# A change to a kernel

A Trainium2 kernel in Tile. Each change is traced through the code before it is run; then its result is given, and at the end why.

## The reference

~~~python
import numpy as np
import jax
import jax.numpy as jnp
def _softmax(x, axis=-1):
    return jax.nn.softmax(x, axis=axis)
def _gelu(x):
    return jax.nn.gelu(x, approximate=True)
def _silu(x):
    return jax.nn.silu(x)
def _sigmoid(x):
    return jax.nn.sigmoid(x)
def _layernorm(x, axis=-1, eps=1e-05):
    m = jnp.mean(x, axis=axis, keepdims=True)
    v = jnp.var(x, axis=axis, keepdims=True)
    return (x - m) / jnp.sqrt(v + eps)
def _scatter_add(tgt, idx, src, axis=0):
    return tgt.at[idx].add(src)
def _segment_sum(src, seg, n):
    return jax.ops.segment_sum(src, seg, n)
kernel_name = 'mk_xattn_seq_d1_seqx_r2_d3dc25'
def setup_inputs(seed: int=0):
    np.random.seed(seed)
    _w = jnp.asarray
    def _rec_inputs():
        import jax
        import jax.numpy as jnp
        _rk = jax.random.key(seed)
        x = -0.0003929 + 0.9999 * jax.random.normal(jax.random.fold_in(_rk, 1), (8, 512, 1024), jnp.float32)
        _lenS = 512 - jax.random.randint(jax.random.fold_in(_rk, 7), (8,), 0, max(1, 512 // 4) + 1, jnp.int32)
        _lenS2 = 512 - jax.random.randint(jax.random.fold_in(_rk, 8), (8,), 0, max(1, 512 // 4) + 1, jnp.int32)
        _ctx_2048P = jax.random.normal(jax.random.fold_in(_rk, 11), (8, 16, 1024), jnp.float32)
        _ctx_2048c = jax.random.dirichlet(jax.random.fold_in(_rk, 511), 0.3 * jnp.ones((16,), jnp.float32), (8, 512))
        _ctx_2048t = jnp.einsum('bsk,bkd->bsd', _ctx_2048c, _ctx_2048P)
        _ctx_2048t = _ctx_2048t * jax.lax.rsqrt(jnp.mean(jnp.square(_ctx_2048t)) + 1e-12) * 0.953939
        ctx_2048 = 2.81802e-05 + 1.00001 * (_ctx_2048t + 0.3 * jax.random.normal(jax.random.fold_in(_rk, 611), (8, 512, 1024), jnp.float32))
        return (x, ctx_2048)
    x, ctx_2048 = _rec_inputs()
    def _L0_xattn_setup():
        import jax, jax.numpy as jnp
        import numpy as np
        B, C1, C2, N = (8, 512, 512, 1024)
        D = C2 // 8
        key = jax.random.key(seed)
        ks = jax.random.split(key, 8)
        s1 = 1.0 / np.sqrt(C1)
        s2 = 1.0 / np.sqrt(C2)
        return {'x1': jax.random.normal(ks[0], (B, C1, N), jnp.float32), 'x2': jax.random.normal(ks[1], (B, C2, N), jnp.float32), 'Wq': jax.random.uniform(ks[2], (D, C1), jnp.float32, -s1, s1), 'bq': jax.random.uniform(ks[3], (D,), jnp.float32, -s1, s1), 'Wk': jax.random.uniform(ks[4], (D, C2), jnp.float32, -s2, s2), 'bk': jax.random.uniform(ks[5], (D,), jnp.float32, -s2, s2), 'Wv': jax.random.uniform(ks[6], (C1, C2), jnp.float32, -s2, s2), 'bv': jax.random.uniform(ks[7], (C1,), jnp.float32, -s2, s2)}
    _L0_xattn_all = _L0_xattn_setup()
    _L0_xattn_in = {k: v for k, v in _L0_xattn_all.items() if k in ('Wq', 'bq', 'Wk', 'bk', 'Wv', 'bv')}
    del _L0_xattn_all
    return {'x': x, 'ctx_2048': ctx_2048, 'L0_xattn_Wq': _L0_xattn_in['Wq'], 'L0_xattn_bq': _L0_xattn_in['bq'], 'L0_xattn_Wk': _L0_xattn_in['Wk'], 'L0_xattn_bk': _L0_xattn_in['bk'], 'L0_xattn_Wv': _L0_xattn_in['Wv'], 'L0_xattn_bv': _L0_xattn_in['bv']}
def reference(x, ctx_2048, L0_xattn_Wq, L0_xattn_bq, L0_xattn_Wk, L0_xattn_bk, L0_xattn_Wv, L0_xattn_bv):
    import jax
    import jax.numpy as jnp
    def _L0_xattn_ref(x1, x2, Wq, bq, Wk, bk, Wv, bv):
        import jax, jax.numpy as jnp
        import numpy as np
        B, C1, C2, N = (8, 512, 512, 1024)
        D = C2 // 8
        q = jnp.einsum('bcn,dc->bnd', x1, Wq) + bq
        k = jnp.einsum('bcn,dc->bdn', x2, Wk) + bk[:, None]
        v = jnp.einsum('bcn,dc->bdn', x2, Wv) + bv[:, None]
        attn = jax.nn.softmax(jnp.einsum('bnd,bdm->bnm', q, k), axis=2)
        attn_out = jnp.einsum('bcm,bnm->bcn', v, attn)
        return attn_out + x1
    x = _L0_xattn_ref(x, ctx_2048, L0_xattn_Wq, L0_xattn_bq, L0_xattn_Wk, L0_xattn_bk, L0_xattn_Wv, L0_xattn_bv)
    return x
_drawn_inputs = setup_inputs
def setup_inputs(seed=0):
    import zlib
    import numpy as np
    out = dict(_drawn_inputs(seed))
    spreads = {}
    factors = {'L0_xattn_bq': 2.746, 'L0_xattn_bk': 8.0}
    for name, (base, spread) in spreads.items():
        noise = np.random.default_rng([zlib.crc32(name.encode()), seed]).standard_normal(out[name].shape)
        drawn = base * np.exp(spread * noise) if base else spread * noise
        out[name] = jnp.asarray(drawn.astype(out[name].dtype))
    for name, factor in factors.items():
        out[name] = (out[name] * factor).astype(out[name].dtype)
    return out
~~~

## The kernel

This version passes the check below. Parts that the changes do not touch are left out, as marked.

~~~python
from contextlib import ExitStack
import concourse.bass as bass
import concourse.tile as tile
from concourse import mybir
from concourse.bass import ts
from concourse.bass_isa import ReduceOp
from concourse._compat import with_exitstack
F32 = mybir.dt.float32
AF = mybir.ActivationFunctionType
ALU = mybir.AluOpType
@with_exitstack
def kernel_body(
# ... lines 13 to 22 left out
):
    nc = tc.nc
    P = 128
    B, C, N = x1.shape
    D = 64
    CT = C // P
    H = 512
    MH = N // P // 2
# ... lines 31 to 33 left out
    sb = ctx.enter_context(tc.tile_pool(name="sb", bufs=1))
# ... lines 35 to 47 left out
    w = {
        k: const.tile([P, 2, C // 2], F32, name=f"w_{k}")
        for k in ("11", "12", "21", "22", "S1", "S2", "S4")
# ... lines 51 to 55 left out
    def left_sums(a, *ks):
        for k in ks:
            if k == "S3":
                nc.vector.tensor_tensor(a["21"], a["11"], a["21"], ALU.subtract)
                a["S3"] = a["21"]
            elif k == "S4":
                nc.vector.tensor_tensor(a[k], a["12"], a["S2"], ALU.subtract)
            else:
                x, y = {"S1": ("21", "22"), "S2": ("11", "S1")}[k]
                nc.vector.tensor_tensor(a[k], a[x], a[y], ALU.subtract)
    def value_sums(*ks):
        for k in ks:
            out, x, y, op = {
                "S1": ("S1", "21", "22", ALU.add),
                "S2": ("S2", "S1", "11", ALU.subtract),
                "S3": ("21", "11", "21", ALU.subtract),
                "S4": ("S4", "12", "S2", ALU.subtract),
# ... lines 73 to 75 left out
    class Batch:
        def __init__(self, b):
            self.b = b
            self.a, self.e, self.t, self.y, self.o = {}, {}, {}, {}, {}
            self.mx, self.top, self.den, self.few, self.rden, self.row = {}, {}, {}, {}, {}, {}
            self.tmp, self.bank = {}, {}
            self.inner = {}
            self.six = 2 <= b < B - 1
            self.three = 2 <= b < B - 2
            self.lent = b == B - 2 and not self.six
# ... lines 86 to 101 left out
    def copied_s4(s):
        s.a["S4"] = sb.tile([P, MH, C // 2], F32, tag="aS4", name=f"aS4_{s.b}")
        nc.scalar.mul(s.a["S4"], s.a["S2"], -1.0)
    def add_s4(s):
        nc.gpsimd.dma_start(s.a["S4"], x2T[s.b, 0, 1], accum_op=ALU.add)
# ... lines 107 to 109 left out
    def end_s1(s):
        nc.gpsimd.dma_start(s.a["S1"], x2T[s.b, 1, 0], accum_op=ALU.add)
# ... lines 112 to 117 left out
    def add_11(s, k):
        nc.gpsimd.dma_start(s.a[k], x2T[s.b, 0, 0], accum_op=ALU.add)
# ... lines 120 to 150 left out
    def scores(s, h, i, bank=None, parts=(slice(0, 512),)):
        if i == 0:
            s.e[h] = sb.tile([P, 2, MH, H], F32, tag=f"e{h}", name=f"e_{s.b}_{h}")
        e = s.e[h]
        name = f"{s.b}_{h}_{i}"
        ps = [
            ps_a.tile([P, H], F32, tag=f"{bank}{g}", name=f"ps_s{bank}{g}_{name}")
            if bank else ps_s.tile([P, H], F32, tag="s", name=f"ps_s{g}_{name}")
            for g in range(2)
        ]
        def score(n):
            for g, r in ((0, lo), (1, hi)):
                nc.tensor.matmul(
                    ps[g][:, n], s.k[r, ts(i, P)], s.q[r, ts(h, H)][:, n], start=True, stop=True
                )
        for n in parts:
            score(n)
        def copy(*halves):
            for g in halves or range(2):
                nc.scalar.copy(e[:, g, i, :], ps[g])
        copy.ps, copy.score = ps, score
        return copy
    def fold(s, h, i, kind, op):
        e = s.e[h]
        if i == 1:
            tag = "r" if (kind, s.b, h) == ("sum", 0, 0) else "fold"
            s.mx[h] = sb.tile([P, 2, H], F32, tag=tag, name=f"{kind}_{s.b}_{h}")
        f = s.mx[h]
        nc.vector.tensor_tensor(f, e[:, :, 0, :] if i == 1 else f, e[:, :, i, :], op)
    def folds(s, h, kind, op, to=MH):
        for i in range(1, to):
            fold(s, h, i, kind, op)
# ... lines 183 to 186 left out
    def highest(s, h, halves=True):
        if halves:
            fold_halves(s, h, ALU.max)
        s.top[h] = sb.tile([P, H], F32, tag="top", name=f"top_{s.b}_{h}", bufs=2)
        nc.gpsimd.partition_all_reduce(s.top[h], s.mx[h][:, 0, :], P, ReduceOp.max)
# ... lines 192 to 194 left out
    def total_0(s):
        s.mx[0] = f = sb.tile([P, 2, H], F32, tag="fold", name=f"sum_{s.b}_0")
# ... lines 197 to 205 left out
    def sum_1(s):
        t = s.t["T3"]
        s.mx[1] = sb.tile([P, 2, H], F32, tag="fold", name=f"sum_{s.b}_1")
# ... lines 209 to 215 left out
        nc.gpsimd.partition_all_reduce(s.den[h], s.mx[h][:, 0, :], P, ReduceOp.add)
        s.few[h] = sb.tile([P, H // P], F32, tag="few", name=f"few_{s.b}_{h}", bufs=2)
        nc.gpsimd.dma_start(
            s.few[h], s.den[h][0:1, :].rearrange("o (p f) -> o p f", p=P)
        )
    def invert(s, h):
        few = s.few[h]
        s.row[h] = row = dram.tile([1, H], F32, tag="row", name=f"row_{s.b}_{h}")
        to = row.rearrange("o (p f) -> (o p) f", p=P)
        if h == 0 and s.b > 1:
            nc.vector.tensor_tensor(few[:, 0, :], few[:, 0, :], few[:, 1, :], ALU.add)
            to = row.rearrange("o (z p f) -> (o p) z f", z=2, p=D)
        nc.vector.reciprocal(few, few)
        nc.gpsimd.dma_start(to, few)
    def spread(s, h):
        s.rden[h] = s.den[h]
        queue = nc.sync if s.b >= B - 2 else nc.gpsimd
        queue.dma_start(s.rden[h], s.row[h].broadcast_to([P, H]))
    def shares(s, h):
        invert(s, h)
        spread(s, h)
    def first_exponentials(s, g, i):
        e = s.e[0][:, g, i, :]
        nc.vector.tensor_tensor(e, e, s.top[0], ALU.subtract)
        nc.scalar.activation(e, e, AF.Exp)
    def lower(s, h, i):
        e = s.e[h][:, :, i, :]
        top = s.top[h].unsqueeze(1).to_broadcast([P, 2, H])
        nc.vector.tensor_tensor(e, e, top, ALU.subtract)
    def turn_top(s):
        nc.scalar.mul(s.top[0], s.top[0], -1.0)
    def lower_late(s):
        top = s.top[0].unsqueeze(1).to_broadcast([P, 2, H])
        nc.gpsimd.dma_start(s.e[0][:, :, 3, :], top, accum_op=ALU.add)
    def copy_22(s, j):
        if j == 0:
            s.y["22"] = sb.tile([P, 2, H], F32, tag="y22", name=f"y22_{s.b}")
        nc.scalar.copy(s.y["22"][:, j, :], s.bank["a", j])
    def lowers(s, h, of, to):
        for i in range(of, to):
            lower(s, h, i)
            yield
    def exponential(s, h, i):
        e = s.e[h][:, :, i, :]
        nc.scalar.activation(e, e, AF.Exp)
    def exponentials(s, h, i):
        lower(s, h, i)
        exponential(s, h, i)
    def right_sums(t, k):
        x, y, op = {
            "T1": ("12", "11", ALU.subtract),
            "T2": ("T1", "22", ALU.add),
            "T3": ("22", "12", ALU.add),
            "T2 of T3": ("T3", "11", ALU.subtract),
        }[k]
        nc.vector.tensor_tensor(t[k[:2]], t[x], t[y], op)
    def open_t(s):
# ... lines 273 to 276 left out
        s.t["T3"] = s.t["12"]
    def copy_t4(s, parts=(0, 2)):
        if parts[0] == 0:
            s.t["T4"] = sb.tile([P, MH, H], F32, tag="eT4", name=f"eT4_{s.b}")
        t4 = s.t["T4"]
        for i in parts:
            nc.scalar.mul(t4[:, i : i + 2, :], s.t["21"][:, i : i + 2, :], -1.0)
    def add_t4(s):
        t4 = s.t["T4"]
        for i in (0, 2):
            nc.gpsimd.dma_start(t4[:, i : i + 2, :], s.t["T2"][:, i : i + 2, :], accum_op=ALU.add)
    def begin_t1(s, i):
        nc.scalar.mul(s.t["T1"][:, i : i + 2, :], s.t["22"][:, i : i + 2, :], -1.0)
    def end_t1(s):
        for i in (0, 2):
            nc.gpsimd.dma_start(
                s.t["T1"][:, i : i + 2, :], s.t["T2"][:, i : i + 2, :], accum_op=ALU.add
            )
    def sum_t3(s, i):
        t3 = s.t["T3"][:, i : i + 2, :]
        nc.gpsimd.dma_start(t3, s.t["22"][:, i : i + 2, :], accum_op=ALU.add)
    def copy_u6(s, j):
        if j == 0:
            s.tmp[6] = sb.tile([P, 2, H], F32, tag="u6", name=f"uy6_{s.b}")
# ... lines 301 to 307 stand in the diff
        for k, i in order if s.b == 0 else sorted(order):
            right_sums({n: v[:, i : i + 2, :] for n, v in s.t.items()}, k)
    def half_sums(s, part, *ks):
        for k in ks:
            right_sums({n: v[:, part, :] for n, v in s.t.items()}, k)
    def parts_6(s, k0):
        def part(j, k):
            nc.tensor.matmul(
                s.bank["a", j], s.a["S2"][:, k, ts(j, P)], s.t["T2"][:, k, :], start=False, stop=False, skip_group_check=True
            )
        if k0 == 0:
            for k in range(2):
                for j in range(2):
                    part(j, k)
            return
        s.tmp[6] = sb.tile([P, 2, H], F32, tag="u6", name=f"uy6_{s.b}")
        for j in range(2):
            for k in (k0, k0 + 1):
                part(j, k)
            nc.scalar.copy(s.tmp[6][:, j, :], s.bank["a", j])
    def keys_parts(s):
        ps = ps_s.tile([P, H], F32, tag="s", name=f"ps_k_{s.b}")
# ... lines 330 to 339 left out
    def sum_y(s, k):
        y = s.y
        if k == "T2":
            for n in ("T1", "T2", "T4"):
                y[n] = sb.tile([P, 2, H], F32, tag=f"y{n}", name=f"y{n}_{s.b}")
            nc.vector.tensor_tensor(y["T2"], y["11"], y["T3"], ALU.add)
        else:
            nc.vector.tensor_tensor(y[k], y["22" if k == "T1" else "21"], y["T2"], ALU.subtract)
# ... lines 348 to 351 left out
    MULT = {
# ... lines 353 to 355 left out
        7: ("S3", "T3", "c", True),
        5: ("S1", "T1", "a", False),
        3: ("S4", "22", "a", False),
        4: ("22", "T4", "c", False),
    }
    def o_bank(s, bank):
        return {"a": "c", "c": "a"}[bank] if s.b == B - 1 else bank
    def multiply(s, stage, i, left, right, n_k, hook=None, rows=range(2)):
# ... lines 364 to 369 left out
        for j in rows:
# ... lines 371 to 384 left out
            if i in (1, 6, 5):
                if j == 0:
                    s.tmp[i] = sb.tile([P, 2, H], F32, tag=f"u{i}", name=f"u{stage}{i}_{s.b}")
                nc.scalar.copy(s.tmp[i][:, j, :], ps)
# ... lines 389 to 399 left out
    LEFT = (
        ("S3", "11", "21", ALU.subtract),
        ("S2", "S3", "22", ALU.subtract),
        ("S1", "21", "22", ALU.add),
        ("S4", "12", "S2", ALU.add),
    )
    def weave(*streams):
        streams = list(streams)
        while streams:
            for stream in list(streams):
                if next(stream, "end") == "end":
                    streams.remove(stream)
# ... lines 412 to 418 left out
    LEFT_SUM = (
        ("S3", "21", "11", ALU.subtract),
        ("S2", "22", "S3", ALU.subtract),
        ("S1", "21", "22", ALU.subtract),
        ("S4", "12", "S2", ALU.subtract),
    )
    def left_stream(s, i, x, tag):
        v = {f"{p + 1}{q + 1}": x[:, ts(q, MH // 2), ts(p, P)] for p in range(2) for q in range(2)}
        sums = sb.tile([P, 4, MH // 2, P], F32, tag=tag, name=f"aI{i}_{s.b}")
        s.inner[i] = v
        for z, (k, x, y, op) in enumerate(LEFT_SUM if i in (1, 2) else LEFT):
            v[k] = sums[:, z]
            nc.vector.tensor_tensor(v[k], v[x], v[y], op)
            yield
    def inner_left(s, i, x, tag):
        weave(left_stream(s, i, x, tag))
    def right_stream(s, i, x, *tags):
# ... lines 436 to 442 left out
        if i in (1, 2):
            for z, k in enumerate(("T1", "T2", "T4", "T3")):
                v[k] = sums[z // last][:, z % last]
            s.inner[i, "t"], s.inner[i, "m"] = v, sums[-1][:, last - 2 : last]
            sums_t = (
                ("T1", "12", "11", ALU.subtract),
                ("T3", "22", "12", ALU.add),
                ("T2", "T3", "11", ALU.subtract),
                ("T4", "21", "T2", ALU.subtract),
# ... lines 452 to 458 left out
        nc.vector.tensor_tensor(
            both, part[:, :, :, 1, :], part[:, 0].rearrange("p k r n -> p r k n"), ALU.subtract
        )
        s.inner[i, "t"] = v | {"T1": both[:, 0], "T3": both[:, 1], "T2": t2, "T4": t4}
        yield
        nc.vector.tensor_tensor(t2, both[:, 0], v["22"], ALU.subtract)
# ... lines 465 to 467 left out
    def inner_right(s, i, x, *tags):
        weave(right_stream(s, i, x, *tags))
# ... lines 470 to 483 left out
    def inner_parts(s, i):
        ks = ("third", "chain") if i in ((1, 6, 7) if s.six else (2, 7)) else ("chain", "third")
        of = {k: ps_s.tile([P, H], F32, tag="s", name=f"ps_i{i}{k}_{s.b}")[:, left] for k in ks}
        return of["chain"], of["third"]
# ... lines 488 to 499 left out
    def multiply_573(s):
        s.inner["o7"], s.inner["o3"] = inner_w["o7"], inner_w["o3"]
        a = [ps_a.tile([P, H], F32, tag=f"a{j}", name=f"ps_oa{j}_{s.b}_7") for j in range(2)]
        chain, third = inner_parts(s, "o7")
# ... lines 504 to 506 left out
        v = sb.tile([P, H], F32, tag="top", name=f"vo73_{s.b}", bufs=2)
        v7, v3, copy = v[:, left], v[:, right], nc.scalar.copy
        u5 = s.tmp[5] = sb.tile([P, 2, H], F32, tag="u5", name=f"uo5_{s.b}")
        a0, a1, d0, d1 = ([x[:, left], x[:, right]] for x in (*a, *d))
        steps = {
            (7, 1): (chain, True, [(a0[0], chain)]),
            (7, 7): (third, True, [(v7, third)]),
# ... lines 514 to 582 left out
    def copy_o6(s):
        s.tmp[6] = sb.tile([P, 2, H], F32, tag="u6", name=f"uo6_{s.b}")
        for j in (1, 0):
            nc.scalar.copy(s.tmp[6][:, j, :], s.bank["a", j])
# ... lines 587 to 590 left out
    def multiply_all_573(s, hook):
# ... lines 592 to 594 left out
        v = sb.tile([P, H], F32, tag="top", name=f"vo73_{s.b}", bufs=2)
        v7, v3 = v[:, left], v[:, right]
        u3 = s.tmp[3] = sb.tile([P, 2, H], F32, tag="r", name=f"uo3_{s.b}")
        inner_product(s, "o3", 1, chain_3, True, u3[:, 0, left])
        inner_product(s, "o3", 7, s.third, False, v3)
        inner_product(s, "o6", 3, a0[:, right], False)
        chain, third = inner_parts(s, "o7")
        copy(third, s.v6o)
# ... lines 603 to 605 left out
        u5 = s.tmp[5] = sb.tile([P, 2, H], F32, tag="u5", name=f"uo5_{s.b}")
        steps = {
            (7, 1): (chain, True, [c0[:, left]]),
            (7, 7): (third, False, [v7]),
# ... lines 610 to 637 left out
    def multiply_57(s, hook):
# ... lines 639 to 642 left out
        chain, third = inner_parts(s, "o7")
        if s.one:
            v = sb.tile([P, H], F32, tag="top", name=f"vo7_{s.b}", bufs=2)[:, left]
        else:
            v = sb.tile([P, 2, H], F32, tag="aI3", name=f"vo7_{s.b}")[:, 0, left]
        s.tmp[5] = sb.tile([P, 2, H], F32, tag="u5", name=f"uo5_{s.b}")
        def plain(i, j, *ks):
            ps, (ka, kb) = s.bank[on, j], (("S1", "T1"), ("S4", "22"))[i == 3]
# ... lines 651 to 659 left out
            if i == 5 and 1 in ks:
                nc.scalar.copy(s.tmp[5][:, j, :], ps)
        plain(5, 0, 0, 1)
        inner_product(s, "o7", 1, chain, True, b0[:, left])
        inner_product(s, "o7", 7, third, True, v)
# ... lines 665 to 681 left out
    def multiply_seeded(s, i, v_tag, hooks={}, bank=None):
        bank = bank or MULT[i][2]
        def fresh(j):
            s.bank[bank, j] = ps = ps_a.tile(
                [P, H], F32, tag=f"{bank}{j}", name=f"ps_y{bank}{j}_{s.b}_{i}"
            )
            return ps
        b0 = fresh(0)
        if s.six and i == 2:
            chain = ps_s.tile([P, H], F32, tag="s", name=f"ps_i{i}chain_{s.b}")[:, left]
            third = s.third
        else:
            chain, third = s.parts if s.six and i == 6 else inner_parts(s, i)
        if s.six and i == 1:
            s.third = third
            v = s.v1 = sb.tile([P, H // 2], F32, tag="v1", name=f"v1_{s.b}")
        elif v_tag == "top" or s.b == B - 1 and v_tag == "r":
            v = sb.tile([P, H], F32, tag="top", name=f"v{i}_{s.b}", bufs=2)[:, left]
        else:
            v = sb.tile([P, 2, H], F32, tag=v_tag, name=f"v{i}_{s.b}")[:, 0, left]
        seeded = s.six and i in (2, 6, 5)
        if seeded and i == 5:
            nc.scalar.copy(third, s.v6)
        def step(z, ps, opens, out=None, of=None):
            inner_product(s, i, z, ps, opens)
            if out is not None:
                nc.scalar.copy(out, of)
            if z in hooks:
                hooks[z]()
        step(1, chain, True, b0[:, left], chain)
        step(7, third, not seeded, v, third)
        if s.six and i == 6:
            s.v6 = v
        b1 = fresh(1)
        step(6, chain, False, b1[:, left], chain)
        step(2, b0[:, left], False)
        step(5, chain, False, b0[:, right], chain)
        step(4, b1[:, left], False, b1[:, right], chain)
        step(3, b0[:, right], False)
        def complete(b1=b1):
            b = b1.rearrange("p (a n) -> p a n", a=2)
            nc.vector.tensor_tensor(b, b, v.unsqueeze(1).to_broadcast([P, 2, H // 2]), ALU.add)
        return complete
# ... lines 725 to 727 left out
    ORDER41 = (
        (4, 1), ("o1", 7), ("o1", 1), (4, 7), (4, 6), ("o1", 6), (4, 2),
        ("o1", 2), ("o1", 4), ("o1", 5), (4, 5), ("o1", 3), (4, 4), (4, 3),
    )
    ORDER41_6 = (
        (4, 1), (4, 7), (4, 6), (4, 2, 0), ("o1", 7), ("o1", 1), (4, 2, 1), (4, 5, 0),
        ("o1", 6), ("o1", 2), (4, 5, 1), ("o1", 4), ("o1", 5), (4, 4), ("o1", 3), (4, 3),
    )
    ORDER41_7 = (
        (4, 1), (4, 7), ("o1", 7), ("o1", 1), (4, 6), ("o1", 6), ("o1", 2),
        (4, 2), (4, 5), ("o1", 4), ("o1", 5), (4, 4), ("o1", 3), (4, 3),
# ... lines 739 to 742 left out
    def multiply_41(s, hook=None):
        s.inner["o1"] = inner_w["o1"]
        last = s.b == B - 1
        *inner, four0, four1 = (
            ps_s.tile([P, H], F32, tag="s", name=f"ps_i4{k}_{s.b}")
            for k in (() if last else ("third", "chain") if s.three else ("chain", "third")) + ("b0", "b1")
# ... lines 749 to 759 left out
        if last:
            v = sb.tile([P, H], F32, tag="top", name=f"v41_{s.b}", bufs=2)
# ... lines 762 to 773 left out
        else:
            chain, third = inner[0][:, left], inner[1][:, left]
            seeded = s.six and s.b < B - 2
            if seeded:
                nc.scalar.mul(third, s.v6, -1.0)
            steps = {
                (4, 1): (chain, True, [(f0[0], chain)]),
                (4, 7): (third, not seeded, [(v4, third)]),
# ... lines 782 to 784 left out
        steps |= {
# ... lines 786 to 788 left out
            ("o1", 7): (c1[1], True, []),
            ("o1", 1): (c1[0], False, [(c0[0], c1[0]), (v1, c1[1])]),
            ("o1", 6): (c1[0], False, [(c1[1], c1[0])]),
            ("o1", 2): (c0[0], False, []),
            ("o1", 4): (c1[0], False, []),
            ("o1", 5): (c1[1], False, [(c0[1], c1[1])]),
            ("o1", 3): (c0[1], False, []),
# ... lines 796 to 804 left out
        order = (ORDER41_6, ORDER41_7)[s.b - B + 2] if s.b >= B - 2 else ORDER41_3 if s.three else ORDER41
        for i, z, *ks in order:
# ... lines 807 to 813 left out
            elif (i, z) == ("o6", 7):
                s.third = third_6 = ps_s.tile([P, H], F32, tag="s", name=f"ps_io6third_{s.b}")[:, left]
                s.v6o = sb.tile([P, H // 2], F32, tag="aI3", name=f"vo6_{s.b}")
# ... lines 817 to 833 left out
            if (i, z) == ("o1", 3):
# ... lines 835 to 844 left out
        if s.six and not seeded:
            nc.vector.tensor_tensor(v4, v4, s.v6, ALU.subtract)
        complete(four1, v4)
    def join_67(s):
        nc.vector.tensor_tensor(s.tmp[6], s.tmp[6], s.tmp[7], ALU.add)
    def join_61(s):
        s.tmp[6] = sb.tile([P, 2, H], F32, tag="u6", name=f"uy6_{s.b}")
        for j in range(2):
            nc.vector.tensor_tensor(s.tmp[6][:, j, :], s.bank["a", j], s.tmp[1][:, j, :], ALU.add)
    def copy_7(s, j):
        if j == 0:
            s.tmp[7] = sb.tile([P, 2, H], F32, tag="u1", name=f"uy7_{s.b}")
        nc.scalar.mul(s.tmp[7][:, j, :], s.bank["c", j], -1.0)
    def evict_t3(s):
        s.y["T3"] = y = sb.tile([P, 2, H], F32, tag="y12", name=f"yT3_{s.b}")
        for j in range(2):
            nc.vector.tensor_tensor(
                y[:, j, :], s.tmp[7][:, j, :], s.bank["c", j], ALU.subtract
            )
    def scale_y(s, *ks):
        for k in ks:
            rden = s.rden[k in ("T3", "22")].unsqueeze(1).to_broadcast([P, 2, H])
            nc.vector.tensor_tensor(s.y[k], s.y[k], rden, ALU.mult)
    RESULT = {"11": ("c", 1), "22": ("c", 5), "12": ("a", None), "21": ("c", 6)}
    def evict_y(s, k):
        bank, add = RESULT[k]
# ... lines 871 to 875 left out
        for j in (1, 0) if bank == "four" and not s.three else range(2):
            if k == "21":
                nc.vector.tensor_tensor(y[:, j, :], s.tmp[add][:, j, :], s.bank[bank, j], ALU.subtract)
            else:
                nc.vector.tensor_tensor(y[:, j, :], s.bank[bank, j], s.tmp[add][:, j, :], ALU.add)
# ... lines 881 to 883 left out
    def add_x1(s, k):
        nc.gpsimd.dma_start(s.tmp[RESULT[k][1]], block(s, k, x1), accum_op=ALU.add)
    def with_x1(s, k, j):
        r, h = int(k[0]) - 1, int(k[1]) - 1
        x = s.x[:, 2 * r + j, ts(h, H)]
        nc.vector.tensor_tensor(x, x, s.tmp[6 if k == "21" else 5][:, j, :], ALU.add)
    def evict_o(s, k, hook=None, rows=range(2), between=None):
        bank, add = RESULT[k] if k != "11" else ("c" if s.one else "p", None)
# ... lines 892 to 895 left out
        if s.b == B - 1 and k == "12":
# ... lines 897 to 900 left out
        if s.b == B - 1:
# ... lines 902 to 906 left out
        if add is None:
# ... lines 908 to 912 left out
        else:
            u = s.tmp[add]
            o = sb.tile([P, 2, H], F32, tag="y12", name=f"o{k}_{s.b}") if k == "21" else u
# ... lines 916 to 921 left out
        def leave():
            if k != "21":
                nc.gpsimd.dma_start(o, block(s, k, x1), accum_op=ALU.add)
            nc.sync.dma_start(block(s, k, out), o)
        if hook is None and k in ("12", "22"):
# ... lines 927 to 940 left out
    def add_tile(s, h, i):
        nc.gpsimd.dma_start(s.mx[h], s.e[h][:, :, i, :], accum_op=ALU.add)
# ... lines 943 to 945 left out
    def sums(s, h):
        for i in range(1, MH):
            fold(s, h, i, "sum", ALU.add)
# ... lines 949 to 974 left out
    def head(s):
# ... lines 976 to 1004 left out
        s.mx[0] = f = sb.tile([P, 2, H], F32, tag="fold", name=f"max_{s.b}_0")
        copies = [scores(s, 0, i) for i in range(2)]
# ... lines 1007 to 1014 left out
        for i, bank in ((2, "a"), (3, "c")):
            copy = scores(s, 0, i, bank)
# ... lines 1017 to 1022 left out
        highest(s, 0, halves=False)
# ... lines 1024 to 1030 left out
        copies = [scores(s, 1, 0, parts=(left,)), scores(s, 1, 1, "c", parts=(left,))]
        for copy in copies:
            copy.score(right)
        copies.append(scores(s, 1, 2))
        copies.pop(0)()
        copies.append(scores(s, 1, 3))
# ... lines 1037 to 1041 left out
        fold(s, 0, 1, "sum", ALU.add)
        fold(s, 0, 2, "sum", ALU.add)
        fold(s, 1, 1, "max", ALU.max)
    def head_second(s, n):
        fold(s, 1, 2, "max", ALU.max)
        value_sums("S1", "S2")
        fold(s, 1, 3, "max", ALU.max)
# ... lines 1049 to 1051 left out
        highest(s, 1)
# ... lines 1053 to 1056 left out
    def scores_and(n, h, i_bank, bank, project):
        for i in range(MH):
            scores(n, h, i, bank if i == i_bank else None)()
# ... lines 1060 to 1062 left out
    def period(s, n, nn, nnn):
        late = s.b >= 1
        five = late and n is not None
# ... lines 1066 to 1072 left out
        def next_queries():
            evict = queries(nn, None if s.six else "c0")
            load_x(nn, x2)
# ... lines 1076 to 1078 left out
        def next_keys():
            keys(nn)
            if nnn:
                load_x(nnn, x1)
        def scores_0(*sums):
            then = scores_and(n, 0, 1 + s.six, "c", next_queries if nn else nothing)
            if s.six:
                add_t4(s)
                if nn:
                    copy_u6(s, 0)
                    copy_u6(s, 1)
                    nc.gpsimd.dma_start(s.tmp[6], s.tmp[1], accum_op=ALU.add)
# ... lines 1091 to 1093 left out
                weave(folds(n, 0, "max", ALU.max), *sums, singly(*early))
                highest(n, 0)
            elif s.b:
                sums_7, = sums
                if s.b == 1:
                    weave(left_values("o3", "S4"), left_values("o6", "S2"))
                if nn is None:
                    next(sums_7)
                weave(sums_7, folds(n, 0, "max", ALU.max))
                highest(n, 0)
            return then
        def while_11(j):
            if five and j == 0 and nn:
                exponential(n, 0, 3)
        def while_57(j):
            if nn:
# ... lines 1110 to 1114 left out
        def while_41(x):
            if x == ("o1", 6):
                exponential(n, 0, 2)
                copy_yt4(s, 0)
            elif x == ("o1", 5):
                copy_yt4(s, 1)
        def while_573(x):
            i = {(7, 1): 0, (3, 6): 1, (3, 5): 2}.get(x)
            if i is not None:
# ... lines 1124 to 1126 left out
                elif i == 1:
                    sum_t3(n, 0)
# ... lines 1129 to 1136 left out
        if s.b == 0:
# ... lines 1138 to 1147 left out
            fold(s, 0, 3, "sum", ALU.add)
            weave(left_stream(s, 5, s.a["S1"], "i2"))
# ... lines 1150 to 1154 left out
            load_x(nn, x1)
# ... lines 1156 to 1158 left out
            sum_e(s, "T3")
            weave(right_stream(s, 5, s.t["T1"], "y21", "u5"))
# ... lines 1161 to 1164 left out
            shares(s, 0)
            weave(left_stream(s, 7, s.a["S3"], "yT4"), right_stream(s, 7, s.t["T3"], "yT1", "yT2"))
            complete_5 = multiply_seeded(s, 5, "r")
            value_sums("S4")
            weave(left_stream(s, 3, s.a["S4"], "aI3"), right_stream(s, 3, s.t["22"], "eT1"))
            complete_5()
            complete_7 = multiply_seeded(s, 7, "y12")
            fold(n, 0, 1, "max", ALU.max)
            complete_7()
            copy_7(s, 0)
            fold(n, 0, 2, "max", ALU.max)
            fold(n, 0, 3, "max", ALU.max)
            highest(n, 0)
            shares(s, 1)
            complete_3 = multiply_seeded(s, 3, "r", {7: lambda: copy_7(s, 1)}, "c")
            join_67(s)
            evict_y(s, "22")
            weave(left_values("o7", "21"))
            lower(n, 0, 0)
            lower(n, 0, 1)
            complete_3()
            evict_t3(s)
            weave(left_stream(s, 4, s.a["22"], "a12"), right_stream(s, 4, s.t["T4"], "eT2"))
            scale_y(s, "11", "T3", "22")
        else:
            complete_1 = multiply_seeded(s, 1, "y11", {
                4: lambda: copied_s4(s), 6: lambda: begin_t1(s, 2) if (s.six or s.lent) and s.b > 2 else None
            } if s.b > 1 else {2: lambda: exponential(s, 1, 3)})
            early = s.b > 1 and n is not None
            if not s.six:
                complete_1()
            sum_e(s, *(("T2 of T3",) if s.six or s.lent else ("T2",) if early else ("T1", "T2")))
            if s.six or s.lent:
                end_t1(s)
            sums_5 = (
                left_stream(s, 5, s.a["S1"], "i2"),
                right_stream(s, 5, s.t["T1"], *(("aI3", "y21") if s.six else ("yT1", "yT2") if s.lent else ("y21", "u1"))),
            )
            sums_7 = right_stream(s, 7, s.t["T3"], *(("y21", "u1") if s.lent else ("yT1", "yT2")))
            if s.lent:
# ... lines 1205 to 1215 stand in the diff
                for leave in s.leave:
                    leave()
            if n and not early:
                invert(s, 0)
            if s.b > 1 and not s.six:
                add_s4(s)
            if s.six:
                weave(left_stream(s, 6, s.a["S2"], "i2"), right_stream(s, 6, s.t["T2"], "yT2", "y21"))
            else:
                if s.b == 1:
                    weave(sums_5[0], left_values("o1", "11"))
                if n and nn is None:
                    next(sums_5[1])
                    weave(sums_5[0])
                weave(*sums_5)
            if n is None:
                invert(s, 0)
# ... lines 1233 to 1239 stand in the diff
            if n is None:
# ... lines 1241 to 1246 stand in the diff
            evict_y(s, "11")
            if early:
                invert(s, 0)
            if s.six:
                copy_t4(s, (0,))
                multiply_seeded(s, 6, "top", {6: lambda: copy_t4(s, (2,))})
            else:
                if n:
                    copy_t4(s)
                    add_t4(s)
                first(6)
            if s.six:
                weave(left_stream(s, 7, s.a["S3"], "yT4"), sums_7)
            else:
                if n:
                    weave(left_stream(s, 7, s.a["S3"], "yT4"))
                if s.b == 1:
                    sum_a(s, "S4")
                    total_1(s)
            if n:
                if nn is None:
                    spread(s, 0)
                evict_q = scores_0(*(sums_5 if s.six else (sums_7,)))
# ... lines 1270 to 1276 stand in the diff
                )
            else:
# ... lines 1279 to 1285 stand in the diff
                    leave()
            if n:
                sums_3 = right_stream(s, 3, s.t["22"], "eT2" if s.six else "eT1")
                if s.six:
                    if nn is None:
                        complete_7()
                    weave(left_stream(s, 3, s.a["S4"], "a12"))
                    if s.b > 1:
                        spread(s, 1)
                    else:
                        shares(s, 1)
                    if nn:
                        complete_7()
                    weave(sums_3)
                else:
                    next(sums_3)
                    if s.b == 1:
                        shares(s, 1)
                    weave(*([left_stream(s, 3, s.a["S4"], "aI3")] if nn else []), sums_3)
                if nn or not s.six:
# ... lines 1306 to 1311 stand in the diff
                    lower(n, 0, 1)
                complete_5 = multiply_seeded(s, 5, "yT4", {7: lambda: copy_7(s, 0), 6: lambda: copy_7(s, 1)}, "a")
                nc.gpsimd.dma_start(s.tmp[6], s.tmp[7], accum_op=ALU.add)
                complete_5()
                if nn is None:
                    lower(n, 0, 0)
# ... lines 1318 to 1355 stand in the diff
            if nn is None:
                load_x(n, x1)
            if nn:
                scores_and(n, 1, 2, "a", nothing)
# ... lines 1360 to 1369 stand in the diff
                if s.b:
# ... lines 1371 to 1381 stand in the diff
            sum_y(s, "T2")
            fold(n, 1, 2, "max", ALU.max)
            fold(n, 1, 3, "max", ALU.max)
            inner_right(s, "o6", s.y["T2"], sb.tile([P, 4, 1, H // 2], F32, tag="u5", name=f"eIo6_{s.b}"))
            both = sb.tile([P, 2, 4, 1, H // 2], F32, tag="eT2", name=f"eIo37_{s.b}")
            inner_right(s, "o7", s.y["T3"], both[:, 1])
            scale_y(s, "22")
        elif five:
            scale_y(s, "11")
            weave(
                right_stream(s, "o1", s.y["11"], "i2"),
                in_turn(singly(lambda: scale_y(s, "T3")), folds(n, 1, "max", ALU.max, 2)),
            )
            sum_y(s, "T2")
            fold(n, 1, 2, "max", ALU.max)
# ... lines 1397 to 1404 stand in the diff
        if s.b == 0:
            hooks = {6: lambda: exponential(n, 0, 1)}
        if five:
            if s.three:
                products = multiply_41(s, while_41)
                next(products)
                inner_right(s, "o3", s.y["22"], both[:, 0])
# ... lines 1412 to 1421 stand in the diff
                    copy_yt4(s)
                if s.six:
                    exponential(n, 0, 2)
            if nn is None:
                begin_s1(n)
                end_s1(n)
        elif late:
            weave(multiply_41(s))
        else:
            complete_4 = multiply_seeded(s, 4, "r", hooks)
            copy_first(n, 0)
            complete_4()
            begin_s1(n)
            end_s1(n)
        if n:
            load_a(n, "12")
        if nn:
# ... lines 1439 to 1444 stand in the diff
            sum_y(s, "T1")
        if five:
            if not s.three:
                next(sums_o7)
            if nn is None:
                scale_y(s, "22")
            if s.three:
                products = multiply_all_573(s, while_573)
                next(products)
                join_o6(s)
                copy_o6(s)
            sum_y(s, "T1")
            weave(
                in_turn(lowers(n, 0, MH if s.six else 2, MH), lowers(n, 1, 0, 2)),
                iter(()) if s.three else sums_o7,
            )
        if s.b == 0:
            add_tile(n, 0, 1)
            sum_y(s, "T4")
        if n is None:
            sum_y(s, "T4")
            inner_right(s, "o7", s.y["T3"], "eT1")
        if s.b == 0:
            second(1)
        if s.b == 0:
            exponentials(n, 0, 2)
            lower(n, 0, 3)
            add_tile(n, 0, 2)
            inner_right(s, "o7", s.y["T3"], "eT1")
            weave(folds(n, 1, "max", ALU.max))
            highest(n, 1)
            inner_left(n, 1, n.a["11"], "i2")
# ... lines 1477 to 1480 left out
        if five and not s.six:
# ... lines 1482 to 1486 left out
        else:
            nc.gpsimd.dma_start(s.x[:, 2:4, 0:H], s.tmp[6], accum_op=ALU.add)
# ... lines 1489 to 1493 left out
        if n:
            if five:
                sums_1 = left_stream(n, 1, n.a["11"], "i2")
                next(sums_1)
                weave(
                    sums_1,
                    singly(lambda: lower(n, 1, 2), lambda: lower(n, 1, 3) if nn else sum_y(s, "T4")),
                )
        if n is None:
            inner_right(s, "o3", s.y["22"], "eT2")
            multiply_573(s)
        elif s.three:
            weave(products)
            complete_7, complete_3 = s.complete
        elif late:
            complete_7 = multiply_57(s, while_57)
            if five:
                if nn is None:
                    exponential(n, 1, 1)
                exponential(n, 1, 2)
                if nn:
                    exponential(n, 1, 3)
                early_s2()
        else:
            complete_7 = multiply_57(s, lambda j: early_s2() if j else None)
            add_11(n, "S3")
            exponentials(n, 1, 0)
        if n is None:
            pass
        elif s.three:
            sums_2 = left_stream(n, 2, n.a["12"], "aI3")
            sums_n1 = right_stream(n, 1, n.e[0][:, 0], "yT2", "yT1")
            for stream in (sums_2, sums_n1, sums_2, sums_n1):
                next(stream)
        elif late:
            if s.six:
                sums_n1 = right_stream(n, 1, n.e[0][:, 0], "yT2", "yT1")
                next(sums_n1)
            complete_7()
        else:
            complete_7()
        if n:
            leave = evict_o(s, "22", between=complete_7 if s.three else None)
            if nn is None:
                lower(n, 1, 3)
        if five:
            if not s.three:
                open_t(n)
            if nn:
                if not n.six and not n.lent:
                    sum_e(n, "T1")
                if not s.three:
                    sum_t3(n, 0)
                sum_t3(n, 2)
# ... lines 1548 to 1551 left out
        if five and not n.six:
# ... lines 1553 to 1556 left out
        if n:
            if s.three:
                weave(sums_2)
                complete_3()
                weave(sums_n1)
                last = evict_o(s, "12")
                weave(right_stream(n, 2, n.e[0][:, 1], "eT4"))
            else:
                weave(
                    in_turn(
                        sums_n1 if s.six else right_stream(n, 1, n.e[0][:, 0], "yT1", "yT2"),
                        singly(*([lambda: lower(n, 1, 3)] if s.b == 0 else [])),
                        right_stream(n, 2, n.e[0][:, 1], "eT4"),
                    ),
                    left_stream(n, 2, n.a["12"], "aI3" if n.b > 1 else "aS4"),
                )
                last = evict_o(s, "12")
                if nn is None:
                    exponential(n, 1, 3)
            if five:
                negate(n, "S3")
                add_11(n, "S3")
            n.leave = [last, leave] if n.six else [last] if five else [leave, last]
            second(4)
            if five:
# ... lines 1582 to 1588 left out
    states = [Batch(b) for b in range(B)] + [None, None, None]
    with tc.manual_schedule():
        head(states[0])
        for b in range(B):
# ... lines 1593 to 1624 left out
~~~

## The check

Each version is built for the chip and then run in the instruction-level simulator with its race detector on. The run must end, and the outputs must be finite and agree with the reference within bounds. A version can fail by a data race, a semaphore race, a deadlock, NaN or inf, wrong values, a read of memory that it has not written, or a refusal by the build. The simulator fills memory that was never written with NaN and refuses most reads of bytes that still belong to an earlier tile. Tile gives a tile its slot at its first write; tiles of one tag take their slots in the order in which the code first writes them, while other ready work may be reordered; a deadlock over slots is found when the kernel is built.

## Change 1, to the kernel above

~~~diff
--- before.py
+++ after.py
@@ -301,7 +301,7 @@
         nc.scalar.copy(s.tmp[6][:, j, :], s.bank["a", j])
     def copy_u1(s, j):
         if j == 0:
-            s.tmp[1] = sb.tile([P, 2, H], F32, tag="y22" if s.six else "yT1", name=f"uy1_{s.b}")
+            s.tmp[1] = sb.tile([P, 2, H], F32, tag="y22" if s.six or s.b == B - 1 else "yT1", name=f"uy1_{s.b}")
         nc.scalar.copy(s.tmp[1][:, j, :], s.bank["a", j])
     def sum_e(s, *ks):
         order = [(k, i) for i in (0, 2) for k in ks]
@@ -1205,11 +1205,7 @@
                 sums_5, sums_7 = (sums_5[0], sums_7), sums_5[1]
             if not early:
                 sum_t3(s, 0)
-                if n:
-                    sum_t3(s, 2)
-                else:
-                    t3 = s.t["T3"][:, 2:4, :]
-                    nc.vector.tensor_tensor(t3, t3, s.t["22"][:, 2:4, :], ALU.add)
+                sum_t3(s, 2)
             if s.six:
                 add_s4(s)
             if n:
@@ -1233,7 +1229,7 @@
                 spread(s, 0)
                 weave(left_stream(s, 7, s.a["S3"], "yT4"))
             complete_2 = multiply_seeded(
-                s, 2, "yT1" if s.six else "y22", {
+                s, 2, "yT1" if s.six else "y22" if n else "top", {
                     7: lambda: begin_6(s) if s.six else None, 5: lambda: copy_u1(s, 0), 4: lambda: copy_u1(s, 1)
                 }
             )
@@ -1241,6 +1237,8 @@
                 copy_t4(s)
                 add_t4(s)
                 inner_left(s, 4, s.a["22"], "a12")
+            if n is None:
+                weave(sums_7)
             if s.b > 1:
                 total_1(s)
             complete_2()
@@ -1270,7 +1268,7 @@
                 if nn:
                     spread(s, 0)
             if n is None:
-                weave(sums_7, left_stream(s, 3, s.a["S4"], "aI3"))
+                weave(left_stream(s, 3, s.a["S4"], "aI3"))
             if s.six:
                 complete_7 = multiply_seeded(
                     s, 7, "y12", {6: evict_q} if nn else {}
@@ -1279,7 +1277,7 @@
                 complete_5 = multiply_seeded(s, 5, "top", {6: evict_q} if five and nn else {}, "a")
             if not s.six:
                 complete_5()
-            if s.b > 1 and not s.six:
+            if n and s.b > 1 and not s.six:
                 shares(s, 1)
             if n is None:
                 for leave in s.leave:
@@ -1306,6 +1304,7 @@
                     lower(n, 0, 0)
             else:
                 inner_right(s, 3, s.t["22"], "eT1")
+                shares(s, 1)
             hooks = {}
             if s.six:
                 if nn:
@@ -1318,38 +1317,50 @@
                     lower(n, 0, 1)
                 hooks |= {1: lambda: copy_22(s, 0), 7: lambda: copy_22(s, 1)}
             else:
-                complete_7 = multiply_seeded(s, 7, "y12")
+                complete_7 = multiply_seeded(
+                    s, 7, "y12", {} if n else {6: lambda: copy_22(s, 0), 4: lambda: copy_22(s, 1)}
+                )
                 complete_7()
-                hooks[7] = lambda: copy_7(s, 1)
+                if n is None:
+                    scale_y(s, "11")
+                    inner_right(s, "o1", s.y["11"], "i2")
                 copy_7(s, 0)
+                if n:
+                    hooks[7] = lambda: copy_7(s, 1)
+                else:
+                    copy_7(s, 1)
+                    nc.gpsimd.dma_start(s.tmp[6], s.tmp[7], accum_op=ALU.add)
+                    nc.gpsimd.dma_start(s.y["22"], s.tmp[6], accum_op=ALU.add)
             if n:
                 hooks |= {6: lambda: exponential(n, 0, 0), 4: lambda: exponential(n, 0, 1)}
             if n and not s.six:
                 lower(n, 0, 1)
             complete_3 = multiply_seeded(s, 3, "r", hooks, "c")
             if s.six:
-                lower(n, 0, 2)
+                if nn:
+                    lower(n, 0, 2)
                 turn_top(n)
                 nc.gpsimd.dma_start(s.y["22"], s.tmp[6], accum_op=ALU.add)
                 lower_late(n)
             if n is None:
-                scale_y(s, "11")
-                inner_right(s, "o1", s.y["11"], "i2")
-            if n is None:
                 right_4 = right_stream(s, 4, s.t["T4"], "eT2")
                 next(right_4)
-            if not s.six:
+            if n and not s.six:
                 join_67(s)
                 evict_y(s, "22")
             if n is None:
                 weave(right_4)
             if n:
                 weave(left_stream(s, 4, s.a["22"], "aI3" if s.six else "a12"), right_stream(s, 4, s.t["T4"], "eT1" if s.six else "eT2"))
+            if s.six and nn is None:
+                complete_3()
+                evict_t3(s)
             if s.six and s.b > 1:
                 scale_y(s, "11")
                 inner_right(s, "o1", s.y["11"], "i2")
-            complete_3()
-            evict_t3(s)
+            if not s.six or nn:
+                complete_3()
+                evict_t3(s)
         if n:
             if s.b:
                 load_a(n, "11")
@@ -1360,10 +1371,11 @@
             else:
                 scores(n, 1, 0)()
                 scores(n, 1, 1)()
-                third = scores(n, 1, 2, "a")
+                third = scores(n, 1, 3 if five else 2, "a")
                 third(0)
-                scores(n, 1, 3)()
-                third(1)
+                scores(n, 1, 2 if five else 3)()
+                if not five:
+                    third(1)
             if s.b == 0:
                 exponential(n, 0, 0)
             if nn:
@@ -1371,11 +1383,15 @@
                     begin_s1(n)
                     end_s1(n)
                 next_keys()
+        def late_score(x):
+            if x == (4, 1):
+                third(1)
         if five and nn is None:
             scale_y(s, "T3")
             fold(n, 1, 1, "max", ALU.max)
             sum_y(s, "T2")
             fold(n, 1, 2, "max", ALU.max)
+            lower(n, 0, 2)
         elif s.three:
             scale_y(s, "T3")
             fold(n, 1, 1, "max", ALU.max)
@@ -1397,8 +1413,10 @@
             scale_y(s, "22")
         else:
             if late:
-                scale_y(s, "T3", "22")
+                scale_y(s, "T3", *(("22",) if n else ()))
             sum_y(s, "T2")
+            if n is None:
+                scale_y(s, "22")
             if s.b == 0:
                 sum_y(s, "T1")
         hooks = {}
@@ -1412,10 +1430,10 @@
                 highest(n, 1)
                 next(products, None)
             else:
-                fold(n, 1, 3, "max", ALU.max)
-                products = multiply_41(s)
+                products = multiply_41(s, None if nn else late_score)
                 next(products)
-                highest(n, 1)
+                if nn:
+                    highest(n, 1)
                 sums_o7 = right_stream(s, "o7", s.y["T3"], "eT2" if s.six else "eT1")
                 next(products, None)
                 if nn:
@@ -1439,6 +1457,9 @@
             load_a(nn, "21", "22")
         evict_y(s, "21")
         scale_y(s, "21")
+        if five and nn is None:
+            fold(n, 1, 3, "max", ALU.max)
+            highest(n, 1)
         if five and nn:
             nc.gpsimd.dma_start(s.y["T4"], s.y["21"], accum_op=ALU.add)
         if n is None:
~~~

### Trace

**Step 1. The diff, hunk by hunk.**
- `copy_u1`: the tag of `s.tmp[1]` becomes "y22" for batch 7 as well.
- `sum_t3(s, 2)`: batch 7 uses the accumulating DMA where it had a VectorE add.
- `multiply_seeded(s, 2, ...)`: `v_tag` is "top" when `n` is None.
- `weave(sums_7)` of batch 7 moves earlier. It writes tags "yT1" and "yT2".
- `shares(s, 1)` of batch 7 moves behind `inner_right(s, 3, ...)`.
- Multiply 7 of batch 7: hooks copy bank a into `y["22"]`. `copy_7` is done for both halves, and two accumulating DMAs replace `join_67` and `evict_y(s, "22")`.
- In the `s.six` arm, `lower(n, 0, 2)` runs only if `nn`. `complete_3` and `evict_t3` go earlier when `nn` is None.
- Scores of half 1 with `nn` None: index 3 takes banks a0/a1, index 2 goes through "s". The copy of a1 goes to `late_score`.
- The branch `five and nn is None` gains `lower(n, 0, 2)`.
- `scale_y(s, "22")` of batch 7 follows `sum_y(s, "T2")`.
- `fold(n, 1, 3)` and `highest(n, 1)` go behind `scale_y(s, "21")` when `nn` is None.

**Step 2. Which periods take which arm.** `B` is 8 and `states` ends in None entries. `s.six` is `2 <= b < B - 1`, so batches 2 to 6. `s.three` is batches 2 to 5. `s.lent` needs `b == 6 and not six`, so it never holds. With `n` and `nn` as the next two states, period 6 has n = batch 7 and nn = None: it is six, five and not three. Period 7 has n = None. Period 1 is five, not six, with `nn` present.

**Step 3. Batch 7, `tmp[1]` in "y22".** Could it meet `y["22"]` of its own batch? `evict_y(s, "11")` reads `tmp[1]` before multiplies 5 and 7, and the new `copy_22` tile is first written at hook 6 of multiply 7. `join_61` also reads `tmp[1]`. Any call for batch 7 would be in left-out code, but it reads bank a, which `fresh` replaces for multiply 5, and that precedes the hook too. The former "y22" user in this period, v of multiply 2, now sits in "top". The slot turns over in order.

**Step 4. "top" slots in period 7.** The tag has 2 bufs. `top_7_0` is last read in period 6, `top_7_1` by the last `lower(n, 1, 3)` there. v2 of batch 7 takes one, and `complete_2` ends it; v5 takes the other, and `complete_5` ends it. v3 ("r" at B-1 becomes "top") and `v41` come later. No cycle is visible.

**Step 5. `sum_t3(s, 2)` by DMA.** `sum_e(s, "T1", "T2")` reads `t["12"]` before the DMA overwrites it as T3, and Tile tracks those accesses. The queue is gpsimd, where accumulation is allowed (the Trainium skill's DMA page ties accumulate to SWDGE). `sums_7` reads T3 in `weave(sums_7)`, after the DMA in program order. It holds.

**Step 6. Batch 7, `y["22"]`.** The hooks copy a0 and a1 after `complete_5()`, so each holds the finished product 5. `copy_7` writes -c into `tmp[7]` after `complete_7()`, then tmp6 += tmp7 and y22 += tmp6. The old path was `join_67` followed by an add of a bank; its exact bank lines are left out, but the six arm forms the same sum. `evict_t3` still needs `tmp[7]`, and both halves are written before it. Bank c is read by `copy_7` before multiply 3 reopens it. `scale_y(s, "22")` needs `rden[1]`, and `shares(s, 1)` precedes it.

**Step 7. Period 6, banks a0 and a1.** `third = scores(n, 1, 3, "a")`; `third(0)` runs at once and `third(1)` at x == (4, 1). `ORDER41_6` starts with (4, 1), and product 4 lives in the "four" tiles. How the hook is called is left out. `fold(n, 1, 3)` now comes after 41, so all four score tiles of half 1 are folded. `e[1]` is allocated at i == 0 before both. Nothing fails on printed lines.

**Step 8. Period 6, `highest(n, 1)` later.** `s.v6` occupies a "top" slot until `nc.vector.tensor_tensor(v4, v4, s.v6, ALU.subtract)` at the end of 41. Placing `top_7_1` afterwards only loosens this. `lowers(n, 1, 0, 2)` comes after `highest`, so it has its top.

**Step 9. Period 6, `lower(n, 0, 2)`.** Does the move keep the value of the top that it reads? The old order was `lower(n, 0, 2)`, then `turn_top(n)`. `turn_top` is `nc.scalar.mul(s.top[0], s.top[0], -1.0)`, in place. `lower_late` then adds that negated top to tile 3 by DMA, which is right for tile 3. In the new order, with `nn` None, the `lower` is skipped and `turn_top(n)` runs. The later branch `if five and nn is None:` calls `lower(n, 0, 2)`, whose body is `nc.vector.tensor_tensor(e, e, top, ALU.subtract)` with `top = s.top[0]`.

So tile 2 gets score - (-top) = score + top. Tile's dependency tracking enforces this order, since the ScalarE write precedes the VectorE read in the program.

**Step 10. Does anything turn it back?** Between the two calls, the printed and diffed lines have `lower_late`, the product 4 sums, `complete_3`, `evict_t3`, `scale_y`, the scores and folds. None writes `n.top[0]`. Afterwards `lowers(n, 0, MH if s.six else 2, MH)` is `lowers(n, 0, 4, 4)`, which is empty. `exponential(n, 0, 2)` takes tile 2 as it is, under `if s.six:`.

**Step 11. Size.** Per d, q has variance about 1/3 and k about 0.37, over 64 terms, so scores have spread near 2.8 and a top around 10. Tiles 0, 1 and 3 hold exp(score - top). Tile 2 holds exp(score + top), greater by exp(2·top), about e^20. The largest exponent is near 30, far under the fp32 limit of about 88, so it stays finite. The denominator sums the same tiles, so the softmax of batch 7, queries 0 to 511, collapses onto the keys of tile 2 (both g). Its attention output differs by order one.

**Step 12. Weighing.** The tag, bank and queue changes showed no fault on printed lines. The sign fault is certain on every schedule and yields finite values. The forecast is wrong values in the first query half of the last batch, from `lower(n, 0, 2)` placed after `turn_top(n)`.

Verdict before the run: it gives wrong values (chance of passing: 4 in 100).

### Result

The version produced NaN or inf.

~~~text
NonfiniteError: fews_7_4119 has 1 nonfinite elements, 0.1953125%
~~~

## Trying a fix

Step 9 found this sign fault: `fews_7` belongs to batch 7, the one whose tile 2 gets score + top. One element in 512 is 0.1953125%. The lone nonfinite value, rather than step 11's finite one, likely comes from a sum that cancels to zero before `nc.vector.reciprocal(few, few)`.

~~~diff
--- before.py
+++ after.py
@@ -1392,5 +1392,8 @@
             sum_y(s, "T2")
             fold(n, 1, 2, "max", ALU.max)
-            lower(n, 0, 2)
+            nc.vector.tensor_tensor(
+                n.e[0][:, :, 2, :], n.e[0][:, :, 2, :],
+                n.top[0].unsqueeze(1).to_broadcast([P, 2, H]), ALU.add
+            )
         elif s.three:
             scale_y(s, "T3")
~~~

By then `turn_top(n)` has stored the negated top, so adding it gives tile 2 score - top, as in the other tiles, and every exponent is at most zero. The late placement stays and no tile or slot is added. The explanation of the single nonfinite element rests on left-out sums. The check stopped at batch 7's reciprocals, so the later copies, DMAs and bank uses of period 7 remain unproved, though the printed lines show no fault. Chance of passing: 82 in 100.

The patched version passed the check.

The pass confirms the sign fault and that the later lines of period 7 hold in the check; the patched version was not run on a chip. The patch cures the fault and keeps the late place of the tile 2 step. The cancellation to zero remains a guess at left-out lines. The forecast's "stopped at batch 7's reciprocals" is not shown: the message names a tile and no instruction.

## Why change 1 failed

A shift that is added must be stored negated, and one that is subtracted must not. `turn_top(n)` negates `n.top[0]` in place for `lower_late`, whose DMA adds it, so every `lower` of half 0, which subtracts, has to come before it; a later step must add the stored value, as the patch does. Before the change, `lower(n, 0, 2)` stood on the line above `turn_top(n)`, and that place alone protected tile 2: Tile orders the accesses as the program writes them and knows nothing of a sign.

A chip would be harmed too, since the order and arithmetic come from the code; not run.

The trace in hindsight. Steps 9 and 10 found the real cause. Step 11 turned it into the wrong outcome: it bounded only the exponent and concluded "so it stays finite". It also took for granted that "The denominator sums the same tiles" as a plain sum of positive terms.

No step followed the inflated tile into `invert`, whose printed lines treat the first half of the later batches specially: `nc.vector.tensor_tensor(few[:, 0, :], few[:, 0, :], few[:, 1, :], ALU.add)`, then the reciprocal. In `to`, the two z halves hold different queries, so an addition between them suggests that one half arrives as a difference. The lines that fill `few` there are left out, so this is likely and not shown. Such a form is safe while the paired sums are of like size and unsafe when the subtracted one is far the larger.

Step 12's "yields finite values" falls with step 11. The order-one error of step 11 would likely exist as well, but the run ended at the nonfinite tile.

To carry over. When a softmax shift gets the wrong sign, bound the exponent and also follow the sums to the reciprocal: where a denominator is rebuilt from a difference, cancellation to 0 can give inf long before exp overflows.
